# A change to a kernel

A Trainium2 kernel in raw Bass. Each change is traced through the code before it is run; then its result is given, and at the end why.

## The inputs

From the reference program:

~~~python
kernel_name = 'mk_hybrid_d1_jaxref_r4_f2c84c'
~~~

The reference program's inputs, by name, type and shape:

~~~text
L0_attn_a_X: float32 [4, 2048, 256]
L0_attn_a_q_proj: float32 [256, 256]
L0_attn_a_k_proj: float32 [256, 256]
L0_attn_a_v_proj: float32 [256, 256]
L0_attn_a_o_proj: float32 [256, 256]
L0_attn_b_W_k: float32 [256, 256]
L0_attn_b_W_v: float32 [256, 256]
L0_attn_b_W_c: float32 [256, 256]
L0_attn_b_leaky_key_beta: float32 [1, 16, 1, 1]
L0_attn_b_key_scale: float32 [1, 16, 1, 1]
L0_attn_b_v_coef: float32 [1, 16, 1, 1]
L0_attn_b_val_scale: float32 [1, 16, 1, 1]
L0_ffn_W_r: float32 [256, 256]
L0_ffn_W_k: float32 [256, 256]
L0_ffn_W_v: float32 [256, 256]
L0_ffn_mu_r: float32 [256]
L0_ffn_mu_k: float32 [256]
~~~

## The kernel

This version passes the check below. Parts that the changes do not touch are left out, as marked.

~~~python
from contextlib import ExitStack
import concourse.bass as bass
from concourse import mybir
F32 = mybir.dt.float32
BF16 = mybir.dt.bfloat16
I32 = mybir.dt.int32
ACT = mybir.ActivationFunctionType
ALU = mybir.AluOpType
AX_X = mybir.AxisListType.X
P = 128
B, S, D, H = 4, 2048, 256, 16
DK = D // H
KT = D // P
NT = S // P
CH = 512
NCH = S // CH
TB = CH // P
HG = 4
NHG = H // HG
HS = 32
EPS = 1e-5
NORM_EPS = 1e-10
SCALE = {"A": DK ** -0.5, "B": 1.0}
EXP_SCALING = 10.0
KEY_SCALE_MAX = 11.090339630053647
SAFE = 64.0
NEG = -1.0e30
FLOOR = -1.0e20
K_PART = (0, 1, 2, 0, 1, 0)
Q_PART = (0, 0, 0, 1, 1, 2)
PART_RUNS = ((0, 0, 0, 3), (0, 3, 0, 2), (0, 5, 0, 1), (1, 0, 0, 1), (1, 1, 0, 1), (1, 2, 0, 2), (1, 4, 1, 2))
assert all((K_PART, Q_PART)[_s][_r:_r + _n] == tuple(range(_p, _p + _n)) for _s, _r, _p, _n in PART_RUNS)
MROW = DK * len(K_PART)
KROWS = MROW + 3
RSQRT_MAGIC = 0x5F3759DF
WQ, WK, WV, WO, FR, FK, FV, BK, BV, BC = range(10)
# ... lines 37 to 50 left out
GB = 2
NS_BUF = 3
NP_BUF = 6
BANKS = score_banks()
GROUPS = [BANKS[0:1], BANKS[1:2]] + [BANKS[i:i + GB] for i in range(2, len(BANKS), GB)]
NG = len(GROUPS)
GROUP_END = [sum(len(grp) for grp in GROUPS[:g + 1]) for g in range(NG)]
BANK_AT = [(g, n) for g, grp in enumerate(GROUPS) for n in range(len(grp))]
DIAG = [[(g, grp[0][-1][5], len(grp[0])) for g, grp in enumerate(GROUPS) if grp[0][0][0] == qc and grp[0][0][1] >= TB * qc]
        for qc in range(NCH)]
DIAG_GROUPS = [g for groups in DIAG for g, _, _ in groups]
ND = len(DIAG_GROUPS)
# ... lines 63 to 76 left out
VALUE_SETS = value_sets()
LAST_GROUP = [max(BANK_AT[i][0] for st, _, _ in VALUE_SETS for i, u in st if u[0] == qc) for qc in range(NCH)]
TURN_GROUP = [g + 4 for g in LAST_GROUP]
LOADS = len(PART_RUNS) + 2
FIRST_LOADS = [LOADS] + [len(PART_RUNS)] * (NCH - 1)
assert NG % NS_BUF == 0 and 2 * NG % NP_BUF == 0
MAX_GB = 2
MAX_BUF = NS_BUF * GB // MAX_GB
assert MAX_GB == GB
MAX_PIECES = []
# ... lines 87 to 91 left out
NMP = len(MAX_PIECES)
FIRST_O = [LAST_GROUP[NCH - 2] + 6, LAST_GROUP[NCH - 2] + 9]
FIRST_PROJ = [LAST_GROUP[NCH - 2] + 12, LAST_GROUP[NCH - 2] + 14]
FIRST_LN = [LAST_GROUP[NCH - 2] + 24, LAST_GROUP[NCH - 2] + 27]
FIRST_BANK = 6 + NCH % 2
assert FIRST_LN[1] + 2 < NG
DVE_STEPS = 1024
def hybrid_kernel(nc, t, out):
    with ExitStack() as ctx:
        def sb(name, shape, dt=F32):
            return ctx.enter_context(nc.sbuf_tensor(name, shape, dt))
        def sem(name):
            return ctx.enter_context(nc.semaphore(name))
        part_d = {"A": nc.dram_tensor("part_a", (2, 3 * DK, H, S), BF16, kind="Internal").ap(),
                  "B": nc.dram_tensor("part_b", (1, 3 * DK, H, S), BF16, kind="Internal").ap()}
        rows_d = nc.dram_tensor("max_rows", (2, 3, HG * S), BF16, kind="Internal").ap()
# ... lines 108 to 111 left out
        o_tok = sb("o_tok", [P, NT, D])
# ... lines 113 to 117 left out
        ident = sb("ident", [P, P])
# ... lines 119 to 132 left out
        nw_v = sb("nw_v", [P, P])
# ... lines 134 to 148 left out
        def f32_view(ap):
            return ap.bitcast(F32)
        low = f32_view(stage[:, 0:2, :].rearrange("p a n -> p (a n)"))
        high = f32_view(stage[:, 2:4, :].rearrange("p a n -> p (a n)"))
        def low_buf(i):
            return low[:, i * 1024:(i + 1) * 1024]
        xnt = [low_buf(i).rearrange("p (t d) -> p t d", t=TB) for i in range(2)]
        x_r = low_buf(2).rearrange("p (k n) -> p k n", k=KT)
        first_oT = x_r
        x_k = low_buf(3).rearrange("p (k n) -> p k n", k=KT)
        k_act = low_buf(4).rearrange("p (k n) -> p k n", k=KT)
        r_gate = low_buf(5).rearrange("p (t d) -> p t d", t=TB)
        x_diff = low_buf(6).rearrange("p (k n) -> p k n", k=KT)
        xn3T = low_buf(7).rearrange("p (k n) -> p k n", k=KT)
        kT = high[:, 0:KT * S].rearrange("p (k n) -> p k n", k=KT)
        vT = high[:, KT * S:2 * KT * S].rearrange("p (k n) -> p k n", k=KT)
        w_nat = high[:, 0:10 * 512].rearrange("p (w m d) -> p w m d", w=10, m=KT)
        xnt_a = [o_tok[:, TB * i:TB * (i + 1), :] for i in range(2)]
        sq_k, sq_v = (o_tok[:, TB * i:TB * (i + 1), :].rearrange("p t d -> p (t d)") for i in range(2))
        kn_tok = o_tok[:, 2 * TB:3 * TB, :]
        v_mix = o_tok[:, 3 * TB:4 * TB, :].rearrange("p t d -> p (t d)").rearrange("p (k n) -> p k n", k=KT)
        pf = probs[:, :, :].rearrange("p a n -> p (a n)")
        parts = [pf[:, at:at + 768].bitcast(BF16).rearrange("p (r n) -> p r n", r=3) for at in (0, 768)]
        parts += [last_parts[:, i] for i in range(2)]
        oT = pf[:, 1536:2560].rearrange("p (k n) -> p k n", k=KT)
        v_diff = oT
        sq_b = [pf[:, 3072 + i * 256:3328 + i * 256].bitcast(BF16) for i in range(4)]
        rest = [pf[:, 4096 + i * CH:4096 + (i + 1) * CH] for i in range(2)]
        ps = ctx.enter_context(nc.psum_tensor("ps", [P, 8, CH], F32))
        def bank2(i):
            return ps[:, i:i + 2, :].rearrange("p a n -> p (a n)")
        def ffn_bank(p, c):
            return 6 if p == 1 and c + 1 < NCH else 2
        def tok_bank(bk0, tb):
            return ps[:, bk0 + tb // 2, (tb % 2) * D:(tb % 2 + 1) * D]
        s_w = [sem(f"weight_loaded{i}") for i in range(10)]
        s_par = sem("params_loaded")
        s_rows_set = sem("max_rows_set")
        s_rows = sem("max_rows_stored")
        s_ident = sem("identity_built")
        s_const = sem("constants_built")
        s_pool = sem("pool_step")
        s_wt_ps = sem("weight_transposed")
# ... lines 192 to 233 left out
        s_x2 = sem("ffn_residual")
        s_kb = sem("b_keys_in_psum")
        s_kraw = sem("b_keys_copied")
        s_vb = sem("b_values_in_psum")
        s_vraw = sem("b_values_copied")
        s_scan = sem("b_keys_decayed")
        s_vd = sem("b_value_difference")
        s_vm = sem("b_values_mixed")
        s_kt = sem("b_keys_token_major")
        s_vt = sem("b_values_token_major")
        s_sqk = sem("b_key_squares")
        s_sqv = sem("b_value_squares")
        s_kn = sem("b_keys_normed")
        s_vall = sem("b_values_normed")
        s_vtok = sem("b_values_in_place")
        s_vfac = sem("b_value_factors")
        s_knT = sem("b_keys_channel_major")
        s_hB = sem("b_key_high_part")
        s_r1B = sem("b_key_rest")
        s_midB = sem("b_key_mid_part")
        s_lowB = sem("b_key_low_part")
        s_partsB = [sem(f"b_key_stored{i}") for i in range(4)]
        s_out = [sem(f"out_stored{c}") for c in range(NCH)]
        s_held = sem("wait_passed")
        att = {}
        for a in "AB":
            att[a] = {n: sem(f"{n}_{a}") for n in (
                "kq0", "kq1", *(f"kq_first{c}" for c in range(NCH)), "scores", "probs", "p_free", "vst",
                "masked", "o_ev", "o_T", "o_free", "o_step", "mx_scores", "mx_used", "mx_col", "mx_T", "mx_step", "mx_row",
                "mx_dma")}
        def held(eng):
            eng.sem_inc(s_held, 1)
        def at_most(value, high):
            return nc.s_assert_within(value, 0, high, skip_runtime_bounds_check_because="the branch excludes the last pass")
        block = ctx.enter_context(nc.Block())
        @block.sync
        def _(sp):
# ... lines 271 to 290 left out
            def load_parts(a, u, hg, cols, done):
                for side, r, part, n in PART_RUNS:
                    src = part_d[a][(1 - side) if a == "A" else 0, part * DK:(part + n) * DK,
                                    bass.ds(hg * HG, HG), cols]
                    dst = stage[r * DK:(r + n) * DK, 2 * u + side, :].rearrange("e (j n) -> e j n", j=HG)[:, :, cols]
                    sp.dma_start(dst, src).then_inc(att[a][done], 16)
            def load_rows(a, u, done):
                for side in range(2):
                    sp.dma_start(stage[MROW:KROWS, 2 * u + side, :], rows_d[side]).then_inc(att[a][done], 16)
            def load_group(a, u, hg, inst):
                sp.wait_ge(att[a]["p_free"], (inst + 1) * NG)
                held(sp)
                load_parts(a, u, hg, slice(0, S), f"kq{u}")
                load_rows(a, u, f"kq{u}")
# ... lines 305 to 320 left out
            def attend(a, b):
                with sp.Fori(0, NHG // 2) as g:
                    inst = b * NHG + g * 2
                    maxima_rows(a, 0, g * 2, inst)
                    load_group(a, 1, g * 2 + 1, inst + 1)
                    maxima_rows(a, 1, g * 2 + 1, inst + 1)
                    with sp.If(g < NHG // 2 - 1):
                        load_group(a, 0, at_most(g * 2 + 2, NHG - 1), inst + 2)
            def store_part(a, side, m, i, c, done):
                for r in range(3):
                    sp.dma_start(part_d[a][side, r * DK:(r + 1) * DK, m * (H // KT):(m + 1) * (H // KT),
                                           c * CH:(c + 1) * CH].rearrange("e h n -> h e n"),
                                 parts[i][:, r, :]).then_inc(done, 16)
            def load_x(b, c):
                sp.dma_start(x_res[:, TB * c:TB * (c + 1), :],
                             x_d[bass.ds(b, 1), c].rearrange("o p t d -> (o p) t d")).then_inc(s_x[c], 16)
            with sp.Fori(0, B) as b:
                load_rows("A", 0, "kq_first0")
                for c in range(NCH):
                    for i in range(4):
                        sp.wait_ge(s_low, (b * NCH + c) * 4 + i + 1)
                        store_part("A", i % 2, i // 2, i, c, s_parts[i])
                        if i == (1 if c + 1 == NCH else 3):
                            for side in range(2):
                                sp.wait_ge(s_parts[side], (b * NCH + c + 1) * 48)
                            load_parts("A", 0, 0, slice(c * CH, (c + 1) * CH), f"kq_first{c}")
                for i in range(4):
# ... lines 348 to 378 left out
        def _(pool):
            steps = [0]
            def step(ins):
                steps[0] += 1
                ins.then_inc(s_pool, 1)
            def settle():
                pool.wait_ge(s_pool, steps[0])
            step(pool.memset(ident[:, :], 0.0))
# ... lines 387 to 423 left out
            def low_part(mid_ready, base, i, buf, done):
                pool.wait_ge(mid_ready, base + i + 1)
                pool.tensor_tensor(parts[buf][:, 2, :], rest[i % 2], parts[buf][:, 1, :],
                                   ALU.subtract).then_inc(done, 1)
            def attend(a, b, g):
                sm = att[a]
                for u in range(2):
                    inst = b * NHG + g * 2 + u
                    pool.wait_ge(sm["p_free"], (inst + 1) * NG)
                    held(pool)
                    for c in range(NCH):
                        pool.tensor_copy(
                            v_st[:, u, TB * c:TB * (c + 1), :, 0:DK],
                            v_all[:, TB * c:TB * (c + 1), bass.ds((g * 2 + u) * HG * DK, HG * DK)]
                            .rearrange("p t (j e) -> p t j e", j=HG)).then_inc(sm["vst"], 1)
            def mix(b, p):
                for c in range(NCH):
                    f = b * 2 * NCH + p * NCH + c
                    pool.wait_ge(s_lnC["ffn"], f + 1)
                    now, before = xnT[:, :, c * CH + 1:c * CH + 1 + CH], xnT[:, :, c * CH:c * CH + CH]
                    if c >= 1:
                        pool.wait_ge(s_xr, f)
                    for kt in range(KT):
                        pool.tensor_tensor(x_diff[:, kt, :], now[:, kt, :], before[:, kt, :],
                                           ALU.subtract).then_inc(s_diff, 1)
                    pool.wait_ge(s_relu, f + 1)
                    pool.tensor_tensor(k_act, k_act, k_act, ALU.mult).then_inc(s_kact, 1)
            with pool.Fori(0, B) as b:
                def low_keys(c):
                    for i in range(2):
                        low_part(s_midB, (b * NCH + c) * 2, i, 2 * (c % 2) + i, s_lowB)
# ... lines 455 to 474 left out
                for c in range(NCH):
# ... lines 476 to 481 left out
                    pool.tensor_tensor(v_chunk, v_chunk, v_fac[:, c % 2, :].unsqueeze(2)
                                       .to_broadcast([P, TB * H, DK]), ALU.mult).then_inc(s_vall, 1)
                    if c >= 1:
                        low_keys(c - 1)
# ... lines 486 to 492 left out
        def _(act):
            for i in range(10):
                act.wait_ge(s_wt_ps, i + 1)
                nc.scalar.copy(wT[:, i].rearrange("p k n -> p (k n)"), ps[:, i % 8, :]).then_inc(s_wt, 1)
            act.wait_ge(s_par, 6 * 16)
            nc.scalar.activation(head_col[:, 0:1], head_col[:, 0:1], ACT.Abs).then_inc(s_hp, 1)
# ... lines 499 to 502 left out
            def channel_major(dst, pair, ready, want, done):
                act.wait_ge(ready, want)
                nc.scalar.copy(dst, ps[:, pair:pair + 2, :]).then_inc(done, 1)
            def mid_part(rest_ready, base, i, buf, done):
                act.wait_ge(rest_ready, base + i + 1)
                nc.scalar.copy(parts[buf][:, 1, :], rest[i % 2]).then_inc(done, 1)
            def ln_copy(kind, n, pair, dst):
                channel_major(dst, pair, s_lnT[kind], n + 1, s_lnC[kind])
            def first_copy(b, p, gi):
                n = b * 2 + p
                f = n * NCH
                src = ps[:, FIRST_BANK, :]
                if gi == FIRST_O[0]:
                    act.wait_ge(s_first_oT, n + 1)
                    nc.scalar.copy(first_oT[:, 0, :], src).then_inc(s_first_oC, 1)
                elif gi == FIRST_O[1]:
                    act.wait_ge(s_oTp, f + 1)
                    nc.scalar.copy(first_oT[:, 1, :], src).then_inc(s_oTc, 1)
                elif gi == FIRST_LN[0]:
                    act.wait_ge(s_first_lnT, n + 1)
                    nc.scalar.copy(xnT[:, 0, 1:1 + CH], src).then_inc(s_first_lnC, 1)
                else:
                    act.wait_ge(s_lnT["ffn"], f + 1)
                    nc.scalar.copy(xnT[:, 1, 1:1 + CH], src).then_inc(s_lnC["ffn"], 1)
            def attend(a, b, g, left_used):
                sm = att[a]
# ... lines 529 to 532 left out
                            act.wait_ge(*left_used)
                        if gi in DIAG_GROUPS:
                            act.wait_ge(sm["masked"], inst * ND + DIAG_GROUPS.index(gi) + 1)
                        else:
                            act.wait_ge(sm["scores"], inst * NG + gi + 1)
                        act.wait_ge(sm["p_free"], P_FREE_0 + inst * NG + gi + 1 - NP_BUF)
                        w = len(grp) * CH
                        nc.scalar.activation(
                            probs[:, (u * NG + gi) % NP_BUF, 0:w],
                            ps[:, GB * (gi % NS_BUF):GB * (gi % NS_BUF) + len(grp), :].rearrange("p a n -> p (a n)"),
                            ACT.Exp, scale=SCALE[a]).then_inc(sm["probs"], 1)
                        if u == 1 and gi - 2 in FIRST_O + FIRST_LN:
                            with act.If(g > NHG // 2 - 2):
                                first_copy(b, "AB".index(a), gi - 2)
            def b_squares(b, c):
                act.wait_ge(s_kt, b * NCH + c + 1)
                nc.scalar.activation(sq_k, bank2(0), ACT.Square).then_inc(s_sqk, 1)
                act.wait_ge(s_vt, b * NCH + c + 1)
                nc.scalar.activation(sq_v, bank2(2), ACT.Square).then_inc(s_sqv, 1)
                nc.scalar.copy(v_all[:, TB * c:TB * (c + 1), :].rearrange("p t d -> p (t d)"),
                               bank2(2)).then_inc(s_vtok, 1)
            def mix(b, p):
                f0 = b * 2 * NCH + p * NCH
                e0 = b * NCH
                def o_copy(c):
                    channel_major(oT, 0, s_oTp, f0 + c + 1, s_oTc)
                def ffn_input(c):
                    ln_copy("ffn", f0 + c, 4, xnT[:, :, c * CH + 1:c * CH + 1 + CH])
                def b_inputs(c):
                    cols = slice(c * CH, (c + 1) * CH)
                    channel_major(vT[:, :, cols], 6, s_vb, e0 + c + 1, s_vraw)
                    channel_major(kT[:, :, cols], 4, s_kb, e0 + c + 1, s_kraw)
                for c in range(NCH):
                    f = f0 + c
                    if c + 1 < NCH:
                        o_copy(c + 1)
                    if p == 0 and c >= 1:
                        ffn_input(c)
                    if p == 0 and c + 1 == NCH:
                        b_inputs(c - 2)
                    act.wait_ge(s_kp, f + 1)
                    nc.scalar.activation(k_act, ps[:, 0:2, :], ACT.Relu).then_inc(s_relu, 1)
                    act.wait_ge(s_rp, f + 1)
                    if c >= 1:
                        act.wait_ge(s_x2, f)
                    nc.scalar.activation(r_gate.rearrange("p t d -> p (t d)"), bank2(6),
                                         ACT.Sigmoid).then_inc(s_sig, 1)
                    if p == 1 and c + 1 < NCH:
                        ffn_input(c + 1)
                    if p == 0 and c >= 1:
                        ln_copy("b", e0 + c - 1, 4, xn3T)
                        if c != NCH - 2:
                            b_inputs(c - 1)
                if p == 0:
                    b_squares(b, 0)
                    ln_copy("b", e0 + NCH - 1, 4, xn3T)
                    b_inputs(NCH - 1)
            with act.Fori(0, B) as b:
                ln_copy("a", b * NCH, 0, xnT[:, :, 1:1 + CH])
                for c in range(NCH):
# ... lines 593 to 607 left out
                    nc.scalar.copy(v_all[:, TB * c:TB * (c + 1), :].rearrange("p t d -> p (t d)"),
                                   bank2(2)).then_inc(s_vcopy, 1)
                for i in range(2):
                    act.wait_ge(s_parts[i], (b + 1) * NCH * 48)
# ... lines 612 to 615 left out
                for c in range(1, NCH + 2):
# ... lines 617 to 622 left out
                    if c <= NCH:
                        buf = 2 * ((c - 1) % 2)
                        for i in range(2):
                            act.wait_ge(s_knT, (e - 1) * 2 + i + 1)
                            if c >= 3:
                                act.wait_ge(s_partsB[buf + i], (b * 2 + (c - 1) // 2) * 48)
                            nc.scalar.copy(parts[buf + i][:, 0, :], ps[:, 4 + buf + i, :]).then_inc(s_hB, 1)
                for i in range(2):
                    act.wait_ge(s_partsB[i], (b + 1) * 96)
# ... lines 632 to 636 left out
        def _(pe):
# ... lines 638 to 658 left out
            def to_channels(bk, src):
                for kt in range(KT):
                    for tb in range(TB):
                        last = pe.transpose(ps[:, bk + kt, tb * P:(tb + 1) * P], src[:, tb, kt * P:(kt + 1) * P],
                                            ident[:, :])
                return last
            def to_tokens(bk, src):
                for tb in range(TB):
                    for kt in range(KT):
                        last = pe.transpose(tok_bank(bk, tb)[:, kt * P:(kt + 1) * P],
                                            src[:, kt, tb * P:(tb + 1) * P], ident[:, :])
                return last
            def project_channels(bk, w, m, src):
                for kt in range(KT):
                    last = pe.matmul(ps[:, bk, :], wT[:, w, kt, m * P:(m + 1) * P], src[:, kt, :],
                                     start=(kt == 0), stop=(kt == KT - 1))
                return last
            def project_tokens(bk, w, src):
                for tb in range(TB):
                    for kt in range(KT):
                        last = pe.matmul(tok_bank(bk, tb), src[:, kt, tb * P:(tb + 1) * P], wT[:, w, kt, :],
                                         start=(kt == 0), stop=(kt == KT - 1))
                return last
            def row_maxima(a, u, j, n, probs_before):
# ... lines 683 to 699 left out
                pe.wait_ge(sm["mx_col"], n + 1)
                pe.transpose(ps[0:NT, 6, 0:P], row_max[:, :], ident[:, :]).then_inc(sm["mx_T"], 1)
                pe.wait_ge(sm["mx_dma"], (n + 1) * 48)
            def first_chunk(b, p, inst, gi):
# ... lines 704 to 706 left out
                def turn_half(src, kt):
                    for tb in range(TB):
                        last = pe.transpose(o[:, tb * P:(tb + 1) * P], src[:, tb, kt * P:(kt + 1) * P], ident[:, :])
                    return last
                def project_half(half):
                    for i in range(TB // 2):
                        tb = half * (TB // 2) + i
                        for kt in range(KT):
                            last = pe.matmul(o[:, i * D:(i + 1) * D], first_oT[:, kt, tb * P:(tb + 1) * P],
                                             wT[:, WO if p == 0 else BC, kt, :], start=(kt == 0), stop=(kt == KT - 1))
                    return last
                if gi == FIRST_O[0]:
                    pe.wait_ge(att["AB"[p]]["o_free"], inst * NCH + NCH + 1)
                    turn_half(o_tok[:, 0:TB, :], 0).then_inc(s_first_oT, 1)
                elif gi == FIRST_O[1]:
                    pe.wait_ge(s_first_oC, n + 1)
                    turn_half(o_tok[:, 0:TB, :], 1).then_inc(s_oTp, 1)
                elif gi == FIRST_PROJ[0]:
                    pe.wait_ge(s_oTc, f + 1)
# ... lines 726 to 737 left out
                def first_there(c):
                    pe.wait_ge(sm[f"kq_first{c}"], (b + 1) * 16 * FIRST_LOADS[c])
# ... lines 740 to 792 left out
                def turn(inst, qc):
                    pe.wait_ge(sm["o_ev"], inst * NCH + qc + 1)
                    for tb in range(TB):
                        last = pe.transpose(ps[:, 6 + qc % 2, tb * P:(tb + 1) * P],
                                            o_ev[:, qc % 2, tb * P:(tb + 1) * P], ident[:, :])
                    last.then_inc(sm["o_T"], 1)
# ... lines 799 to 827 left out
                                    turn(inst, qc)
                            if u == 1 and gi in FIRST_O + FIRST_PROJ + FIRST_LN:
                                with pe.If(g > NHG // 2 - 2):
                                    first_chunk(b, "AB".index(a), inst, gi)
                            if gi == NS_BUF:
                                if u == 1:
                                    turn(inst - 1, NCH - 1)
                                else:
                                    with pe.If(g > 0):
                                        turn(inst - 1, NCH - 1)
                return lambda: turn(b * NHG + NHG - 1, NCH - 1)
            def b_tokens(b, c):
                e = b * NCH + c
                pe.wait_ge(s_scan, e + 1)
                if c >= 1:
                    pe.wait_ge(s_kn, e)
                to_tokens(0, kT[:, :, c * CH:(c + 1) * CH]).then_inc(s_kt, 1)
                pe.wait_ge(s_vm, e + 1)
                if c == 0:
                    pe.wait_ge(s_gated, b * 2 * NCH + NCH)
                else:
                    pe.wait_ge(s_vtok, e)
                to_tokens(2, v_mix).then_inc(s_vt, 1)
            def mix(b, p, last_turn):
                f0 = b * 2 * NCH + p * NCH
                e0 = b * NCH
                def o_turn(c):
                    pe.wait_ge(att["AB"[p]]["o_free"], ((b + 1) * NHG - 1) * NCH + c + 3)
                    to_channels(0, o_tok[:, TB * c:TB * (c + 1), :]).then_inc(s_oTp, 1)
                def o_project(c):
                    pe.wait_ge(s_oTc, f0 + c + 1)
                    if c == 1 or p == 1:
                        pe.wait_ge(s_res, f0 + c)
                    else:
                        pe.wait_ge(s_gated, f0 + c - 1)
                    project_tokens(2, WO if p == 0 else BC, oT).then_inc(s_oproj, 1)
                def ln_turn(c):
                    pe.wait_ge(s_ln["ffn"], f0 + c + 1)
                    if p == 0 and c + 1 == NCH:
                        pe.wait_ge(s_lnC["b"], e0 + c - 1)
                    elif p == 0 and c >= 2:
                        pe.wait_ge(s_kraw, e0 + c - 1)
                    to_channels(4, xnt[0]).then_inc(s_lnT["ffn"], 1)
                def hidden(c):
                    pe.wait_ge(s_xk, f0 + c + 1)
                    project_channels(0, FK, 0, x_k)
                    project_channels(1, FK, 1, x_k).then_inc(s_kp, 1)
                    pe.wait_ge(s_xr, f0 + c + 1)
                    if p == 0 and c >= 2:
                        pe.wait_ge(s_vraw, e0 + c - 1)
                    elif p == 1 and c >= 1:
                        pe.wait_ge(s_gated, f0 + c)
                    project_tokens(6, FR, x_r).then_inc(s_rp, 1)
                def ffn_out(c):
                    pe.wait_ge(s_kact, f0 + c + 1)
                    if ffn_bank(p, c) == 6:
                        pe.wait_ge(s_sig, f0 + c + 1)
                    elif c + 1 < NCH:
                        pe.wait_ge(s_res, f0 + c + 2)
                    elif p == 0:
                        pe.wait_ge(s_gated, f0 + c)
                    else:
                        pe.wait_ge(s_res, f0 + c + 1)
                    project_tokens(ffn_bank(p, c), FV, k_act).then_inc(s_fv, 1)
                def b_turn(c):
                    pe.wait_ge(s_ln["b"], e0 + c + 1)
                    if c + 2 >= NCH:
                        pe.wait_ge(s_kraw, e0 + c)
                    to_channels(4, xnt[1]).then_inc(s_lnT["b"], 1)
                def b_project(c):
                    pe.wait_ge(s_lnC["b"], e0 + c + 1)
                    if c + 1 < NCH:
                        pe.wait_ge(s_sig, f0 + c + 2)
                    else:
                        pe.wait_ge(s_vraw, e0 + c)
                    project_channels(6, BV, 0, xn3T)
                    project_channels(7, BV, 1, xn3T).then_inc(s_vb, 1)
                    if c == NCH - 3:
                        pe.wait_ge(s_lnC["ffn"], f0 + NCH)
                    project_channels(4, BK, 0, xn3T)
                    project_channels(5, BK, 1, xn3T).then_inc(s_kb, 1)
# ... lines 909 to 935 left out
            with pe.Fori(0, B) as b:
                def a_turn(c):
                    e = b * NCH + c
                    pe.wait_ge(s_ln["a"], e + 1)
                    if c == 1:
                        pe.wait_ge(s_r1, e * 4 - 3)
                    if c >= 2:
                        pe.wait_ge(s_nmax, e - 1)
                    to_channels(0, xnt_a[c % 2]).then_inc(s_lnT["a"], 1)
                a_turn(0)
                for c in range(NCH):
# ... lines 947 to 961 left out
                    else:
                        pe.wait_ge(s_nmax, e)
                    for side in range(2):
                        for kt in range(KT):
                            last = pe.matmul(ps[0:H, side, :], head_sel[:, kt, :], sq_b[2 * kt + side],
                                             start=(kt == 0), stop=(kt == KT - 1))
                    last.then_inc(s_nrm, 1)
                pe.wait_ge(s_flc, b + 1)
                held(pe)
                pe.matmul(ps[0:1, 0, 0:H], fl_col[:, :], ident[0:H, 0:H], start=True, stop=True).then_inc(s_flr, 1)
                pe.wait_ge(s_fl, b + 1)
                held(pe)
                pe.wait_ge(s_vcopy, (b + 1) * NCH)
                last_turn = attend("A", b)
                mix(b, 0, last_turn)
                for c in range(1, NCH + 1):
                    e = b * NCH + c
                    if c < NCH:
                        b_tokens(b, c)
                    pe.wait_ge(s_kn, e)
                    if c == 1:
                        pe.wait_ge(s_kraw, (b + 1) * NCH)
                    for kt in range(KT):
                        if c >= 3:
                            pe.wait_ge(s_r1B, (e - 3) * 2 + kt + 1)
                        bk = 4 + 2 * ((c - 1) % 2) + kt
                        for tb in range(TB):
                            last = pe.transpose(ps[:, bk, tb * P:(tb + 1) * P],
                                                kn_tok[:, tb, kt * P:(kt + 1) * P], ident[:, :])
                        last.then_inc(s_knT, 1)
                pe.wait_ge(s_vtok, (b + 1) * NCH)
                pe.wait_ge(s_r1B, (b + 1) * NCH * 2 - 2)
                last_turn = attend("B", b)
                mix(b, 1, last_turn)
        @block.vector
        def _(dve):
            for a in "AB":
                dve.sem_inc(att[a]["o_free"], 2)
            steps, base = [0], [0]
            def step(ins):
                steps[0] += 1
                ins.then_inc(s_dve, 1)
            def settle():
                dve.wait_ge(s_dve, base[0] + steps[0])
            def rsqrt(n):
                v, y, w = nw_v[:, 0:n], nw_y[:, 0:n], nw_u[:, 0:n]
                step(nc.vector.tensor_scalar(y.bitcast(I32), v.bitcast(I32), 1, None, ALU.arith_shift_right))
                settle()
                step(nc.vector.tensor_scalar(y.bitcast(I32), y.bitcast(I32), -1.0, float(RSQRT_MAGIC), ALU.mult,
                                             ALU.add))
                settle()
                for _ in range(3):
                    step(nc.vector.tensor_tensor(w, y, y, ALU.mult))
                    settle()
                    step(nc.vector.scalar_tensor_tensor(w, w, -0.5, v, ALU.mult, ALU.mult))
                    settle()
                    step(nc.vector.scalar_tensor_tensor(y, w, 1.5, y, ALU.add, ALU.mult))
                    settle()
            def layernorm(c, kind, n, dst, before):
                for tb in range(TB):
                    step(nc.vector.bn_stats(ln_st[:, tb, :], x_res[:, TB * c + tb, :]))
                settle()
# ... lines 1024 to 1037 left out
            def a_layernorm(b, c):
                dve.wait_ge(s_x[c], (b + 1) * 16)
                layernorm(c, "a", b * NCH + c, xnt_a[c % 2], 2 if c >= 2 else 0)
# ... lines 1041 to 1047 left out
            nc.vector.tensor_tensor(head_row[:, 2, :], head_row[:, 0, :], head_row[:, 0, :],
                                    ALU.mult).then_inc(s_hp, 1)
            dve.wait_ge(s_hp, 5)
            nc.vector.tensor_scalar(flags["B"][:, 0:H], head_row[:, 2, :], SAFE, None, ALU.is_gt)
# ... lines 1052 to 1062 left out
            with dve.Fori(0, B) as b:
                steps[0], base[0] = 0, b * DVE_STEPS + steps_before
                def split_rest(bk, buf, high_ready, base, i, done, low_done, low_before):
                    dve.wait_ge(high_ready, base + i + 1)
                    if low_before:
                        dve.wait_ge(low_done, base + i - 1)
                    nc.vector.tensor_tensor(rest[i % 2], ps[:, bk, :], parts[buf][:, 0, :],
                                            ALU.subtract).then_inc(done, 1)
                def row_maxima(a, n):
# ... lines 1072 to 1083 left out
                    mt = ps[0:NT, 6, 0:P]
                    nc.vector.tensor_scalar(m_part[0][:, :], mt, -1.0, None, ALU.mult).then_inc(sm["mx_step"], 1)
                    dve.wait_ge(sm["mx_step"], n * 3 + 1)
                    nc.vector.scalar_tensor_tensor(m_rest[:, :], mt, -1.0, m_part[0][:, :], ALU.mult,
# ... lines 1088 to 1093 left out
                def first_residual(p):
                    n = b * 2 + p
                    for half, (ready, want, done) in enumerate(((s_first_proj, n + 1, s_first_res),
                                                                (s_oproj, n * NCH + 1, s_res))):
                        res = x_res[:, half * (TB // 2):(half + 1) * (TB // 2), :].rearrange("p t d -> p (t d)")
                        dve.wait_ge(ready, want)
                        nc.vector.tensor_tensor(res, res, ps[:, FIRST_BANK, :], ALU.add).then_inc(done, 1)
                    dve.wait_ge(s_res, n * NCH + 1)
                    layernorm(0, "ffn", n * NCH, xnt[0], 0)
                    held(dve)
                def attend(a):
# ... lines 1105 to 1123 left out
                    def masks(hg, groups):
                        inst = b * NHG + hg
                        for gi, at, n in groups:
# ... lines 1127 to 1133 left out
                            else:
                                units = units.rearrange("p b (n w) -> p b n w", w=P)[:, :, 0:at // P + 1:at // P, :]
                                mask = mask_kq[a][:, :].unsqueeze(1).unsqueeze(1).to_broadcast([P, nb, n, P])
                            nc.vector.tensor_tensor(units, units, mask, ALU.add).then_inc(sm["masked"], 1)
                    def take(hg, qc):
                        inst = b * NHG + hg
                        dve.wait_ge(sm["p_free"], P_FREE_0 + inst * NG + LAST_GROUP[qc] + 1)
                        nc.vector.tensor_copy(o_ev[:, qc % 2, :], ps[:, 6 + qc % 2, :]).then_inc(sm["o_ev"], 1)
                    def normalise(hg, qc):
# ... lines 1143 to 1151 left out
                        nc.vector.tensor_tensor(
                            dst.rearrange("p t (j e) -> p t j e", j=HG), o[:, :, :, 0:DK],
                            rec[:, :, :].unsqueeze(3).to_broadcast([P, TB, HG, DK]),
                            ALU.mult).then_inc(sm["o_free"], 1)
                    def ahead(hg):
                        begin(hg)
                        masks(hg, DIAG[0][:NS_BUF])
# ... lines 1159 to 1182 left out
                def scan(c):
                    e = b * NCH + c
                    cols = slice(c * CH, (c + 1) * CH)
                    dve.wait_ge(s_kraw, e + 1)
                    if c >= 1:
                        dve.wait_ge(s_scan, e)
                    for kt in range(KT):
                        last = nc.vector.tensor_tensor_scan(
                            kT[:, kt, cols], decay[:, kt:kt + 1].to_broadcast([P, CH]), kT[:, kt, cols],
                            0.0 if c == 0 else kT[:, kt, c * CH - 1:c * CH], ALU.mult, ALU.add)
                    last.then_inc(s_scan, 1)
                def mix_values(c):
                    e = b * NCH + c
                    dve.wait_ge(s_vd, e + 1)
                    if c >= 1:
                        dve.wait_ge(s_vt, e)
                    n = CH if c + 1 < NCH else CH - 1
                    for kt in range(KT):
# ... lines 1201 to 1207 left out
                def mix(p):
                    f0 = b * 2 * NCH + p * NCH
                    def chunk(c):
                        return x_res[:, TB * c:TB * (c + 1), :].rearrange("p t d -> p (t d)")
                    def attention_residual(c):
                        dve.wait_ge(s_oproj, f0 + c + 1)
                        nc.vector.tensor_tensor(chunk(c), chunk(c), bank2(2), ALU.add).then_inc(s_res, 1)
                        dve.wait_ge(s_res, f0 + c + 1)
                        layernorm(c, "ffn", f0 + c, xnt[0], min(c, 1))
                    def token_shift(c):
                        f = f0 + c
                        before = xnT[:, :, c * CH:c * CH + CH]
                        if c >= 1:
                            dve.wait_ge(s_rp, f)
                        for kt in range(KT):
                            dve.wait_ge(s_diff, 2 * f + kt + 1)
                            last = nc.vector.scalar_tensor_tensor(x_k[:, kt, :], x_diff[:, kt, :], mu[:, 1, kt:kt + 1],
                                                                  before[:, kt, :], ALU.mult, ALU.add)
                        last.then_inc(s_xk, 1)
                        for kt in range(KT):
                            last = nc.vector.scalar_tensor_tensor(x_r[:, kt, :], x_diff[:, kt, :], mu[:, 0, kt:kt + 1],
                                                                  before[:, kt, :], ALU.mult, ALU.add)
                        last.then_inc(s_xr, 1)
                    def ffn_residual(c):
                        f = f0 + c
                        dve.wait_ge(s_fv, f + 1)
                        dve.wait_ge(s_sig, f + 1)
                        gate = r_gate.rearrange("p t d -> p (t d)")
                        nc.vector.tensor_tensor(gate, gate, bank2(ffn_bank(p, c)), ALU.mult).then_inc(s_gated, 1)
                        dve.wait_ge(s_gated, f + 1)
                        nc.vector.tensor_tensor(chunk(c), chunk(c), gate, ALU.add).then_inc(s_x2, 1)
                        dve.wait_ge(s_x2, f + 1)
                    def b_layernorm(c):
                        layernorm(c, "b", b * NCH + c, xnt[1], min(c, 1))
                    for c in range(NCH):
                        if p == 0 or c == 0:
                            token_shift(c)
                        if p == 0 and c >= 1:
                            b_layernorm(c - 1)
                        if c + 1 < NCH:
                            attention_residual(c + 1)
                            if p == 1:
                                token_shift(c + 1)
                        elif p == 0:
                            scan(0)
                            scan(1)
                            mix_values(0)
                        else:
                            now = steps[0]
                            held(dve)
                            with dve.If(b < B - 1):
                                for n in range(2):
                                    a_layernorm(b + 1, n)
                                held(dve)
                            with dve.Else():
                                dve.sem_inc(s_dve, steps[0] - now)
                        ffn_residual(c)
                    if p == 0:
                        b_layernorm(NCH - 1)
                for c in range(NCH):
# ... lines 1268 to 1272 left out
                    dve.wait_ge(s_nrm, e + 1)
                    nc.vector.tensor_reduce(n_max[:, :, c:c + 1], ps[0:H, 0:2, :], AX_X, ALU.max).then_inc(s_nmax, 1)
                dve.wait_ge(s_nmax, (b + 1) * NCH)
                step(nc.vector.tensor_reduce(n_top[:, :], n_max[:, :, :], AX_X, ALU.max))
                settle()
                step(nc.vector.tensor_tensor(fl_prod[:, :], n_top[:, 0:1], n_top[:, 1:2], ALU.mult))
                settle()
                nc.vector.tensor_scalar(fl_col[:, :], fl_prod[:, :], 1.1 * SCALE["A"] ** 2, SAFE * SAFE, ALU.mult,
                                        ALU.is_gt).then_inc(s_flc, 1)
                dve.wait_ge(s_flr, b + 1)
                nc.vector.tensor_copy(flags["A"][:, 0:H], ps[0:1, 0, 0:H])
                step(nc.vector.tensor_reduce(fl_any[:, :], ps[0:1, 0, 0:H].rearrange("o (g j) -> o g j", j=HG), AX_X,
                                             ALU.max))
                settle()
                held(dve)
                nc.vector.tensor_copy(flags["A"][:, H:H + NHG], fl_any[:, :]).then_inc(s_fl, 1)
                dve.wait_ge(s_fl, b + 1)
                held(dve)
                attend("A")
                mix(0)
                def norm(c):
                    e = b * NCH + c
                    nh = TB * H
                    for side, (ready, sq) in enumerate(((s_sqk, sq_k), (s_sqv, sq_v))):
                        dve.wait_ge(ready, e + 1)
                        step(nc.vector.tensor_reduce(nw_v[:, side * nh:(side + 1) * nh],
                                                     sq.rearrange("p (g e) -> p g e", e=DK), AX_X, ALU.add))
                    if c + 1 == NCH:
                        split_keys(c - 1)
                    settle()
                    step(nc.vector.tensor_scalar(nw_v[:, :], nw_v[:, :], 1.0e-30, None, ALU.max))
                    settle()
                    rsqrt(P)
                    step(nc.vector.tensor_tensor(nw_u[:, :], nw_v[:, :], nw_y[:, :], ALU.mult))
                    settle()
                    step(nc.vector.tensor_scalar(nw_u[:, :], nw_u[:, :], NORM_EPS, None, ALU.add))
                    settle()
                    step(nc.vector.reciprocal(nw_y[:, :], nw_u[:, :]))
                    settle()
                    key_fac = nw_y[:, 0:nh]
                    if c >= 2:
                        dve.wait_ge(s_vall, e - 1)
                    for side, dst in enumerate((key_fac, v_fac[:, c % 2, :])):
                        last = nc.vector.tensor_tensor(
                            dst.rearrange("p (t h) -> p t h", t=TB),
                            nw_y[:, side * nh:(side + 1) * nh].rearrange("p (t h) -> p t h", t=TB),
                            scale_row[:, side, :].unsqueeze(1).to_broadcast([P, TB, H]), ALU.mult)
                        if side == 0:
                            step(last)
                        else:
                            last.then_inc(s_vfac, 1)
                    settle()
                    if c >= 1:
                        dve.wait_ge(s_knT, 2 * e)
                    nc.vector.tensor_tensor(
                        kn_tok.rearrange("p t (h e) -> p (t h) e", e=DK), bank2(0).rearrange("p (g e) -> p g e", e=DK),
                        key_fac.unsqueeze(2).to_broadcast([P, nh, DK]), ALU.mult).then_inc(s_kn, 1)
                def split_keys(c):
                    e = b * NCH + c
                    buf = 2 * (c % 2)
                    for i in range(2):
                        split_rest(4 + buf + i, buf + i, s_hB, e * 2, i, s_r1B, s_lowB, low_before=(c >= 1))
                mix_values(1)
                for c in range(NCH):
                    norm(c)
                    if c + 2 < NCH:
                        scan(c + 2)
                    if 1 <= c < NCH - 1:
                        split_keys(c - 1)
                    if c + 2 < NCH:
                        mix_values(c + 2)
                split_keys(NCH - 1)
# ... lines 1345 to 1348 left out
_WEIGHTS = ["L0_attn_a_q_proj", "L0_attn_a_k_proj", "L0_attn_a_v_proj", "L0_attn_a_o_proj", "L0_ffn_W_r", "L0_ffn_W_k",
            "L0_ffn_W_v", "L0_attn_b_W_k", "L0_attn_b_W_v", "L0_attn_b_W_c"]
_OTHERS = {"X": "L0_attn_a_X", "beta": "L0_attn_b_leaky_key_beta", "key_scale": "L0_attn_b_key_scale",
           "v_coef": "L0_attn_b_v_coef", "val_scale": "L0_attn_b_val_scale", "mu_r": "L0_ffn_mu_r",
           "mu_k": "L0_ffn_mu_k"}
def kernel(**inputs):
# ... lines 1355 to 1360 left out
    for name in _WEIGHTS + list(_OTHERS.values()):
        a = _np.ascontiguousarray(inputs[name])
        arrays[f"in_{name}"] = a
        aps[name] = nc.dram_tensor(f"in_{name}", a.shape, _mybir.dt.from_np(a.dtype), kind="ExternalInput").ap()
    out = nc.dram_tensor("out_0", (B, S, D), F32, kind="ExternalOutput").ap()
# ... lines 1366 to 1371 left out
~~~

## The check

Each version is built for the chip and then run in the instruction-level simulator with its race detector on. The run must end, and the outputs must be finite and agree with the reference within bounds. A version can fail by a data race, a semaphore race, a deadlock, NaN or inf, wrong values, a read of memory that it has not written, or a refusal by the build. The simulator fills memory that was never written with NaN and refuses most reads of bytes that still belong to an earlier tile.

## Change 1, to the kernel above

~~~diff
--- before.py
+++ after.py
@@ -165,7 +165,7 @@
         w_nat = high[:, 0:10 * 512].rearrange("p (w m d) -> p w m d", w=10, m=KT)
         xnt_a = [o_tok[:, TB * i:TB * (i + 1), :] for i in range(2)]
         sq_k, sq_v = (o_tok[:, TB * i:TB * (i + 1), :].rearrange("p t d -> p (t d)") for i in range(2))
-        kn_tok = o_tok[:, 2 * TB:3 * TB, :]
+        kn_tok = o_tok[:, 2 * TB:4 * TB, :].rearrange("p (u t) d -> p u t d", u=2)
         v_mix = o_tok[:, 3 * TB:4 * TB, :].rearrange("p t d -> p (t d)").rearrange("p (k n) -> p k n", k=KT)
         pf = probs[:, :, :].rearrange("p a n -> p (a n)")
         parts = [pf[:, at:at + 768].bitcast(BF16).rearrange("p (r n) -> p r n", r=3) for at in (0, 768)]
@@ -246,6 +246,8 @@
         s_kn = sem("b_keys_normed")
         s_vall = sem("b_values_normed")
         s_vtok = sem("b_values_in_place")
+        s_ktok = sem("b_keys_in_place")
+        s_len = sem("b_lengths")
         s_vfac = sem("b_value_factors")
         s_knT = sem("b_keys_channel_major")
         s_hB = sem("b_key_high_part")
@@ -545,10 +547,16 @@
                             with act.If(g > NHG // 2 - 2):
                                 first_copy(b, "AB".index(a), gi - 2)
             def b_squares(b, c):
-                act.wait_ge(s_kt, b * NCH + c + 1)
+                e = b * NCH + c
+                if c >= 1:
+                    act.wait_ge(s_len, 2 * e)
+                act.wait_ge(s_kt, e + 1)
                 nc.scalar.activation(sq_k, bank2(0), ACT.Square).then_inc(s_sqk, 1)
-                act.wait_ge(s_vt, b * NCH + c + 1)
+                act.wait_ge(s_vt, e + 1)
                 nc.scalar.activation(sq_v, bank2(2), ACT.Square).then_inc(s_sqv, 1)
+                if c >= 2:
+                    act.wait_ge(s_knT, 2 * (e - 1))
+                nc.scalar.copy(kn_tok[:, c % 2].rearrange("p t d -> p (t d)"), bank2(0)).then_inc(s_ktok, 1)
                 nc.scalar.copy(v_all[:, TB * c:TB * (c + 1), :].rearrange("p t d -> p (t d)"),
                                bank2(2)).then_inc(s_vtok, 1)
             def mix(b, p):
@@ -840,7 +848,7 @@
                 e = b * NCH + c
                 pe.wait_ge(s_scan, e + 1)
                 if c >= 1:
-                    pe.wait_ge(s_kn, e)
+                    pe.wait_ge(s_ktok, e)
                 to_tokens(0, kT[:, :, c * CH:(c + 1) * CH]).then_inc(s_kt, 1)
                 pe.wait_ge(s_vm, e + 1)
                 if c == 0:
@@ -987,7 +995,7 @@
                         bk = 4 + 2 * ((c - 1) % 2) + kt
                         for tb in range(TB):
                             last = pe.transpose(ps[:, bk, tb * P:(tb + 1) * P],
-                                                kn_tok[:, tb, kt * P:(kt + 1) * P], ident[:, :])
+                                                kn_tok[:, (c - 1) % 2, tb, kt * P:(kt + 1) * P], ident[:, :])
                         last.then_inc(s_knT, 1)
                 pe.wait_ge(s_vtok, (b + 1) * NCH)
                 pe.wait_ge(s_r1B, (b + 1) * NCH * 2 - 2)
@@ -1295,11 +1303,12 @@
                     nh = TB * H
                     for side, (ready, sq) in enumerate(((s_sqk, sq_k), (s_sqv, sq_v))):
                         dve.wait_ge(ready, e + 1)
-                        step(nc.vector.tensor_reduce(nw_v[:, side * nh:(side + 1) * nh],
-                                                     sq.rearrange("p (g e) -> p g e", e=DK), AX_X, ALU.add))
+                        nc.vector.tensor_reduce(nw_v[:, side * nh:(side + 1) * nh],
+                                                sq.rearrange("p (g e) -> p g e", e=DK), AX_X,
+                                                ALU.add).then_inc(s_len, 1)
                     if c + 1 == NCH:
                         split_keys(c - 1)
-                    settle()
+                    dve.wait_ge(s_len, 2 * (e + 1))
                     step(nc.vector.tensor_scalar(nw_v[:, :], nw_v[:, :], 1.0e-30, None, ALU.max))
                     settle()
                     rsqrt(P)
@@ -1322,11 +1331,10 @@
                         else:
                             last.then_inc(s_vfac, 1)
                     settle()
-                    if c >= 1:
-                        dve.wait_ge(s_knT, 2 * e)
-                    nc.vector.tensor_tensor(
-                        kn_tok.rearrange("p t (h e) -> p (t h) e", e=DK), bank2(0).rearrange("p (g e) -> p g e", e=DK),
-                        key_fac.unsqueeze(2).to_broadcast([P, nh, DK]), ALU.mult).then_inc(s_kn, 1)
+                    dve.wait_ge(s_ktok, e + 1)
+                    keys = kn_tok[:, c % 2].rearrange("p t (h e) -> p (t h) e", e=DK)
+                    nc.vector.tensor_tensor(keys, keys, key_fac.unsqueeze(2).to_broadcast([P, nh, DK]),
+                                            ALU.mult).then_inc(s_kn, 1)
                 def split_keys(c):
                     e = b * NCH + c
                     buf = 2 * (c % 2)
~~~

### Trace

1. Hunks in diff order.
 - `kn_tok` grows from `o_tok[:, 2*TB:3*TB, :]` to `o_tok[:, 2*TB:4*TB, :]`, viewed as two halves.
 - Two semaphores are added, `s_ktok` and `s_len`.
 - `b_squares` gains waits on `s_len` and (c >= 2) `s_knT`, and an ACT copy from `bank2(0)` into `kn_tok[:, c % 2]`.
 - `b_tokens` waits on `s_ktok` instead of `s_kn` before rewriting banks 0-1.
 - The PE transposes read `kn_tok[:, (c - 1) % 2, ...]`.
 - The two reduces of `norm` increment `s_len` instead of `s_dve`, and `settle()` becomes a wait on `s_len`.
 - The last multiply of `norm` works in place on `kn_tok[:, c % 2]`. Its `s_knT` wait goes and an `s_ktok` wait comes.

2. Shapes. `o_tok` is [128, 16, 256] and TB = 4, so the new view covers token blocks 8 to 15, and `u=2` splits them into 8-11 and 12-15. `kn_tok[:, c % 2]` is [128, 4, 256], flattening to 1024 columns, which equals `bank2(0)` (2 banks of 512). The transpose source `kn_tok[:, (c - 1) % 2, tb, kt*P:(kt+1)*P]` is [128, 128]. An ACT read of PSUM with an SBUF write is legal, and the in-place multiply has two SBUF inputs that both start at partition 0. No extra SBUF is taken. Shapes close.

3. `s_len` values. Norm c of batch b has e = 4b + c. Each norm adds 2, so after norm e the count is 2(e + 1), which is what `dve.wait_ge(s_len, 2 * (e + 1))` asks. For b = 0, c = 0 it asks 2; for c = 3, it asks 8; for b = 1, c = 0, it asks 10. All increments come from DVE instructions. The ACT wait `s_len >= 2 * e` for c >= 1 means the earlier reduces have read `sq_k` and `sq_v` before the squares overwrite them. It closes. The step counter loses two per norm in the Python count and in the increments alike, so later `settle()` targets still match; the padding to `DVE_STEPS` at the end of the loop is in lines left out.

4. Could the new waits form a cycle? For c = 1, ACT needs `s_len` 2 (norm 0), `s_kt` 2 and `s_vt` 2. PE gives those after `b_tokens(1)`, which needs `s_ktok` 1 and `s_vtok` 1 from `b_squares(0)`. Norm 0 needs `s_sqk`, `s_sqv` and `s_ktok` 1, all from `b_squares(0)`. For c = 2, ACT needs `s_knT >= 2 * (e - 1)` = 2, the chunk 0 transposes, which PE issues in trip c = 1 after `s_kn` 1. Trip c = 3 needs `s_knT` 4, from PE trip 2. The ACT lines that call `b_squares` in that loop are left out, but these needs all point backwards. No cycle appears in the printed lines.

5. PSUM banks 0-1. Both readers of the keys, the Square and the new copy, are on ACT, whose queue is strict FIFO. PE rewrites banks 0-1 after `pe.wait_ge(s_ktok, e)`, and `s_ktok` is attached to the copy that follows the Square. DVE no longer reads `bank2(0)`, so dropping the `s_kn` wait loses nothing for these banks.

6. Who else owns blocks 12-15? The unchanged line is `v_mix = o_tok[:, 3 * TB:4 * TB, :]...`, blocks 12 to 15. `kn_tok[:, 1]` is therefore the same bytes as `v_mix`, all 4 KiB per partition. Question: is `v_mix` dead whenever an odd chunk uses that half? PE reads it in `to_tokens(2, v_mix)` within every `b_tokens(c)`, after `s_vm >= e + 1`.

7. Even chunks: `kn_tok[:, 0]` is blocks 8-11, the old place, disjoint from `v_mix`, `sq_k` (0-3) and `sq_v` (4-7). Chunk 0 and chunk 2 reuse that half: the ACT copy of chunk 2 waits `s_knT` 2, so the chunk 0 transposes have completed. Even chunks are safe.

8. Chunk 1, batch 0. ACT copies keys into blocks 12-15 after `s_vt >= 2`, so chunk 1's own `v_mix` has been read. DVE order is norm(0), scan(2), `mix_values(2)`, norm(1), scan(3), split_keys(0), `mix_values(3)`. `mix_values(2)` waits `s_vd >= 3` and `s_vt >= 2`, then produces the chunk 2 mix; its writing lines are left out. Assuming it fills `v_mix`, it and the ACT copy are released by the same `s_vt` 2, with nothing between them.

9. A pair that rests on printed lines only. Norm(1) on DVE writes `keys = kn_tok[:, 1]` in place. Its waits are `s_sqk` 2, `s_sqv` 2, `s_len` 4, its own steps and `s_ktok` 2. None is `s_vt` 3. PE in trip c = 2 runs `b_tokens(2)`: it waits `s_scan` 3, `s_ktok` 2, `s_vm` 3, `s_vtok` 2 and then transposes `v_mix`, blocks 12-15. PE waits for `s_kn` 2 only after `b_tokens(2)`. So the DVE write of blocks 12-15 and the PE read of them are unordered in both directions. Any order also leaves one of them with wrong data: the chunk 1 keys and the chunk 2 values cannot both survive there.

10. Further on, the chunk 1 transposes on PE in trip 2 read `kn_tok[:, 1]` after `s_kn` 2. `mix_values(3)` on DVE waits `s_vt` 3, which is signalled by `b_tokens(2)` ahead of those transposes, so `s_vt` 3 does not show that they are complete. The old code avoided all this because keys sat in blocks 8-11 and `s_knT` guarded their rewriting. The Trainium skill's overview of the architecture states that engines run in parallel and meet only through semaphores, and that unsynchronised access to the same memory is a hazard; no semaphore here covers the aliased half.

11. Weighing. Semaphore counts, shapes and PSUM order hold. The aliasing of `kn_tok[:, 1]` with `v_mix` gives unordered accesses between DVE and PE in the first batch, on every schedule, and likely between ACT and DVE too. Wrong values would follow as well, but those appear only when outputs are compared at the end, whereas the race detector meets the overlap during the run. Forecast: a data race on blocks 12-15 of `o_tok`.

Verdict before the run: it fails with a data race (chance of passing: 3 in 100).

### Result

The version failed with a data race.

~~~text
RaceCondition: Single-core race (core 0)
WRITE(o_tok) without proper synchronization with prior op WRITE(o_tok) which is DVE instruction #532, but this WRITE is only synchronized with DVE instructions through #511.
Prior Instruction I-14505 : DVE TensorScalarPtr wait:S[b_values_token_major]>=R[DVE_tmp_11618] out=[dt.float32@o_tok_set+3072:[[4096, 128], [1, 512]]] in=[dt.float32@probs_set+1536:[[6144, 128], [1, 512]], dt.float32@v_coef_set:[[2, 128], [1, 1]], dt.float32@stage_set+13313:[[16384, 128], [1, 512]]] op0=AluOpType.mult reverse0=False op1=AluOpType.add reverse1=False apply_transpose=False is_tensor_scalar_addr=False is_scalar_tensor_tensor=True is_tensor_tensor_scan=False negate_second_output=False 
Current Instruction I-2772 : ACT TensorCopy out=[dt.float32@o_tok_set+3072:[[4096, 128], [1, 1024]]] in=[dt.float32@ps_set:[[4096, 128], [1, 1024]]]  update:S[b_keys_in_place]++1
~~~

## Trying a fix

Step 8 found this fault: the message's prior write, DVE #532 waiting on `b_values_token_major`, is `mix_values` at `o_tok` offset 3072. The current write is ACT's copy into `kn_tok[:, 1]`. Separate storage is needed; moving `v_mix` keeps both key halves and every wait.

~~~diff
--- before.py
+++ after.py
@@ -167,6 +167,6 @@
         sq_k, sq_v = (o_tok[:, TB * i:TB * (i + 1), :].rearrange("p t d -> p (t d)") for i in range(2))
         kn_tok = o_tok[:, 2 * TB:4 * TB, :].rearrange("p (u t) d -> p u t d", u=2)
-        v_mix = o_tok[:, 3 * TB:4 * TB, :].rearrange("p t d -> p (t d)").rearrange("p (k n) -> p k n", k=KT)
         pf = probs[:, :, :].rearrange("p a n -> p (a n)")
+        v_mix = pf[:, 5120:6144].rearrange("p (k n) -> p k n", k=KT)
         parts = [pf[:, at:at + 768].bitcast(BF16).rearrange("p (r n) -> p r n", r=3) for at in (0, 768)]
         parts += [last_parts[:, i] for i in range(2)]
~~~

Columns 5120 to 6143 follow `rest` and fit the 6144-column row. PE finishes reading these probabilities before DVE's value mixes; ACT's `s_vt` waits order PE's last `v_mix` reads before the next attention. Key halves keep `s_knT`, `s_ktok` and `s_kn`. The remaining risk is an unseen use of that probability slot, or a further fault of the new waits hidden by this race; both seem small. A pass is likely. Chance of passing: 86 in 100.

The patched version passed the check.

The pass confirms that separate storage for `v_mix` removes the reported race in the simulator; the patched version was not run on a chip. It cures the fault, adds no wait and gives up no part of the change, though slot 5 of `probs` now also holds the value mixes. That PE has finished with that slot by then is likely: it rests partly on left-out attention lines. The odd key half might have moved there instead; that was not run.

## Why change 1 failed

Before the change the keys sat in blocks 8 to 11, guarded by `s_knT`, and of the two only `v_mix` used blocks 12 to 15, where `s_vm` and `s_vt` ordered DVE against PE; neither orders ACT's new copy of chunk 1 against DVE's mix of chunk 2 there.

The rule is in the Trainium skill's architecture overview: engines run in parallel, and unsynced access to the same memory is a real hazard. A chip would be harmed too (not run): the code needs both the keys of chunk 1 and the value mix of chunk 2 in one place.

The trace in hindsight. Steps 6 and 8 decided it: the aliasing, and `s_vt` 2 releasing both writers. Step 8 assumed that `mix_values` fills `v_mix`, its writing lines being left out; the message bears that out. Step 9's DVE and PE pair rests on printed lines, but the message does not name it. Step 10's DVE write over keys that PE still reads is gone in the patched version, whose `v_mix` lies in `probs`. Step 4's doubt about a cycle is eased for the simulator by the patched version passing with the same waits.

To carry over. When a change enlarges a view of a shared buffer, list every other view of the new bytes. Check that each old and new access of which at least one writes are ordered, across engines by semaphores, directly or through a chain, and that no value is overwritten before its last read.
